# A change to a kernel

A Trainium2 kernel in Tile. Each change is traced through the code before it is run; then its result is given, and at the end why.

## The inputs

From the reference program:

~~~python
kernel_name = 'mk_hybrid_d2_jaxref_r8_92e97d'
~~~

The reference program's inputs, by name, type and shape:

~~~text
L0_attn_a_x_bld: float32 [2, 1024, 128]
L0_attn_a_Wq: float32 [128, 16, 64]
L0_attn_a_Wkv_down: float32 [128, 32]
L0_attn_a_Wk_up: float32 [32, 16, 64]
L0_attn_a_Wv_up: float32 [32, 16, 64]
L0_attn_a_Wout: float32 [16, 64, 128]
L0_attn_b_norm_w: float32 [128]
L0_attn_b_skip_w: float32 [256, 128]
L0_attn_b_in_w: float32 [256, 128]
L0_attn_b_conv_w: float32 [256, 4]
L0_attn_b_conv_b: float32 [256]
L0_attn_b_wd1: float32 [64, 256]
L0_attn_b_wd2: float32 [256, 64]
L0_attn_b_wd2_b: float32 [256]
L0_attn_b_wb: float32 [16, 256]
L0_attn_b_wc: float32 [16, 256]
L0_attn_b_A_log: float32 [256, 16]
L0_attn_b_W_D: float32 [256]
L0_attn_b_out_w: float32 [128, 256]
L0_ffn_W_fc: float32 [512, 128]
L0_ffn_W_proj: float32 [128, 512]
L1_attn_a_gamma: float32 [1, 1, 128]
L1_attn_a_beta: float32 [1, 1, 128]
L1_attn_a_w_qkv: float32 [128, 384]
L1_attn_a_w_out: float32 [128, 128]
L1_attn_a_b_out: float32 [128]
L1_attn_b_w_qkv: float32 [128, 384]
L1_attn_b_b_qkv: float32 [384]
L1_attn_b_w_proj: float32 [128, 128]
L1_attn_b_b_proj: float32 [128]
L1_ffn_Wg: float32 [8, 128, 512]
L1_ffn_Wu: float32 [8, 128, 512]
L1_ffn_Wd: float32 [8, 512, 128]
~~~

## The kernel

This version passes the check below. Parts that the changes do not touch are left out, as marked.

~~~python
from contextlib import ExitStack
import numpy as np
import concourse.bass as bass
import concourse.tile as tile
from concourse import mybir
from concourse._compat import with_exitstack
from concourse.masks import make_causal_mask, make_identity
F32 = mybir.dt.float32
BF16 = mybir.dt.bfloat16
AF = mybir.ActivationFunctionType
ALU = mybir.AluOpType
AX = mybir.AxisListType
ENG = mybir.EngineType
PSUM = bass.MemoryType.PSUM
ALL = {ENG.PE, ENG.DVE, ENG.Activation, ENG.Pool, ENG.SP}
P = 128
B = 2
L = 1024
D = 128
NT = B * L // P
TPB = L // P
EPS = 1e-5
class Ctx:
    def __init__(self, ctx, tc, dram):
        nc = tc.nc
        self.nc, self.tc, self.dram = nc, tc, dram
        self.const = ctx.enter_context(tc.tile_pool(name="const", bufs=1))
        self.small = ctx.enter_context(tc.tile_pool(name="small", bufs=4))
        self.x = self.const.tile([P, NT, D], F32, name="x_res")
        self.ident = self.const.tile([P, P], F32, name="ident")
        make_identity(nc, self.ident)
        self.eps = self.const.tile([P, 1], F32, name="eps")
        nc.vector.memset(self.eps, EPS)
    def load(self, name, src, shape, eng=None, pool=None):
        t = (pool or self.const).tile(shape, F32, name=name)
        (eng or self.nc.sync).dma_start(out=t, in_=src)
        return t
class StagedNorm:
    def __init__(self, g, src, nt, key):
        self.g, self.src, self.nt, self.key = g, src, nt, key
        self.mv = g.small.tile([P, nt, 2], F32, name=f"{key}_mv", bufs=2)
        self.rs = g.small.tile([P, nt], F32, name=f"{key}_rs", bufs=2)
    def stats(self, tiles):
        nc = self.g.nc
        for t in tiles:
            st = self.g.small.tile([P, 6], F32, name="ln_st")
            nc.vector.bn_stats(st, self.src[:, t, :])
            nc.vector.bn_aggr(self.mv[:, t, :], st)
    def root(self):
        self.g.nc.scalar.activation(self.rs, self.mv[:, :, 1], AF.Sqrt, bias=self.g.eps)
    def inverse(self):
        self.g.nc.vector.reciprocal(self.rs, self.rs)
    def apply(self, dst, tiles, eng=None):
        for t in tiles:
            (eng or self.g.nc.gpsimd).tensor_scalar(
                dst[:, t, :], self.src[:, t, :], self.mv[:, t, 0:1], self.rs[:, t : t + 1], ALU.subtract, ALU.mult
            )
def weave(main, side, rate):
    due = 0.0
    for _ in main:
        due += rate
        while due >= 1.0:
            next(side, None)
            due -= 1.0
def drain(steps):
    for _ in steps:
        pass
def transpose4(g, ps, src):
    for t in range(4):
        g.nc.tensor.transpose(ps[:, t, :], src[:, t, :], g.ident)
class LatentAttention:
    C, J, LD = 4, 4, 32
    def __init__(self, g, w, keep):
        self.g, self.w = g, w
        nc, C, J, LD = g.nc, self.C, self.J, self.LD
        self.wvo = keep.tile([P, C, D], F32, name="a0_wvo")
        self.mask = keep.tile([P, P], BF16, name="a0_mask")
        self.identb = keep.tile([P, P], BF16, name="a0_identb")
        nc.vector.tensor_copy(self.identb, g.ident)
        with g.tc.tile_pool(name="a0_mk", bufs=1) as mk:
            maskf = mk.tile([P, P], F32, name="a0_maskf")
            make_causal_mask(nc, maskf, mask_val=-3.0e38)
            nc.vector.tensor_copy(self.mask, maskf)
        self.addm = keep.tile([P, C, P], BF16, name="a0_addm")
        self.ones = keep.tile([P, C, LD], F32, name="a0_ones")
        nc.vector.memset(self.ones, 0.0)
        self.pick = keep.tile([P, C, P], F32, name="a0_pick")
        nc.vector.memset(self.pick, 0.0)
        for c in range(C):
            nc.vector.memset(self.ones[:, c, c::C], 1.0)
            for j in range(J):
                q = slice(32 * j, 32 * j + 32)
                first = 32 * j + 3 * c
                hot = g.small.tile([P, 1], F32, name="a0_hot")
                nc.vector.tensor_reduce(hot[q], g.ident[q, first : first + 3], AX.X, ALU.add)
                nc.vector.tensor_copy(self.addm[q, c, :], hot[q].to_broadcast([32, P]))
                nc.vector.tensor_copy(
                    self.pick[q, c, 32 * j : 32 * j + 32],
                    g.ident[q, 32 * j + c : 32 * j + c + 1].to_broadcast([32, LD]),
                )
    def project(self, pools):
        g, nc, C, J, LD = self.g, self.g.nc, self.C, self.J, self.LD
        self.qT = [p.tile([P, C, L], F32, name=f"a0_qT{b}") for b, p in enumerate(pools)]
        self.latT = [p.tile([P, L], F32, name=f"a0_latT{b}") for b, p in enumerate(pools)]
        self.lat = [p.tile([P, TPB, LD], F32, name=f"a0_lat{b}") for b, p in enumerate(pools)]
        self.nmT = [p.tile([P, L], BF16, name=f"a0_nmT{b}") for b, p in enumerate(pools)]
        with g.tc.tile_pool(name="a0_prep", bufs=1) as prep, g.tc.tile_pool(name="a0_pp", bufs=6, space=PSUM) as pp:
# ... lines 108 to 110 left out
            wc = prep.tile([P, 16 * LD], F32, name="a0_wc")
            wk4 = prep.tile([P, J, LD], F32, name="a0_wk4")
            for j in range(J):
                nc.gpsimd.tensor_copy(wk4[:, j, :], w["wkd"])
            psw = pp.tile([P, 512], F32, name="a0_ps")
            for h in range(16):
# ... lines 117 to 120 left out
            psv = pp.tile([P, C, D], F32, name="a0_ps")
# ... lines 122 to 127 left out
            for n in range(4):
                b, m = divmod(n, 2)
                cols = bass.ts(m, 512)
                u = prep.tile([P, 4, D], F32, name="a0_u", bufs=2)
                uT = prep.tile([P, 512], F32, name="a0_uT", bufs=2)
                ln = StagedNorm(g, g.x[:, 4 * n : 4 * n + 4, :], 4, "a0")
                ln.stats(range(4))
                ln.root()
                ln.inverse()
                ln.apply(u, range(4), nc.vector)
                pt = pp.tile([P, 4, P], F32, name="a0_ps")
                transpose4(g, pt, u)
                nc.vector.tensor_copy(uT, pt.rearrange("p a b -> p (a b)"))
                pl = pp.tile([P, 512], F32, name="a0_ps")
                nc.tensor.matmul(pl, wk4.rearrange("p a b -> p (a b)"), uT, start=True, stop=True)
                nc.scalar.copy(self.latT[b][:, cols], pl)
                plt = pp.tile([P, 4, LD], F32, name="a0_ps")
# ... lines 145 to 147 left out
                for c in range(C):
                    pq = pp.tile([P, 512], F32, name="a0_ps")
                    nc.tensor.matmul(pq, wc[:, bass.ts(c, P)], uT, start=True, stop=True)
                    if c % 2:
                        nc.scalar.copy(self.qT[b][:, c, cols], pq)
                    else:
                        nc.vector.tensor_copy(self.qT[b][:, c, cols], pq)
    def row_maxima(self, b, seq, ps, together):
        nc, C, J = self.g.nc, self.C, self.J
        qT, latT = self.qT[b], self.latT[b]
        nm = seq.tile([P, 2, TPB, C * J], F32, name="a0_nm")
        for i in range(TPB):
            nk = (i + 1) * P
            for c in range(C):
                for half, n0 in enumerate(range(0, nk, 512)):
                    n = min(nk - n0, 512)
                    last = n0 + n == nk
                    ss = [ps.tile([P, together, 512], F32, name="a0_s", tag="a0_s") for _ in range(J // together)]
                    for j in range(J):
                        quad = slice(32 * j, 32 * j + 32)
                        nc.tensor.matmul(
# ... lines 169 to 171 left out
                            start=True,
                            stop=not last,
                        )
                    if last:
# ... lines 176 to 191 left out
        terms = seq.tile([P, TPB, P], BF16, name="a0_terms")
        nc.gpsimd.memset(terms, 0.0)
        rest = nm[:, 0].rearrange("p i (c j) -> p i j c", c=C)
        for t in range(3):
            part = terms.rearrange("p i (j r) -> p i j r", j=J)[:, :, :, t : 3 * C : 3]
            nc.vector.tensor_copy(part, rest)
            if t < 2:
                left = seq.tile([P, TPB, J, C], F32, name=f"a0_left{t}")
                nc.vector.tensor_sub(left, rest, part)
                rest = left
        pt = ps.tile([P, TPB, P], BF16, name="a0_mt", tag="a0_s")
# ... lines 203 to 206 left out
    def attend(self, b, work, ps, ps_o):
        g, nc, C, J = self.g, self.g.nc, self.C, self.J
        qT, latT, lat, nmT = self.qT[b], self.latT[b], self.lat[b], self.nmT[b]
        for half in range(2):
            kbs = list(range(4 * half + 4))
            dT = ps_o.tile([P, 512], F32, name="a0_dT")
            oU = work.tile([P, C, 512], F32, name="a0_oU")
            oTs = {}
            def exponentials(c, kb):
                off = max(kb * P - half * 512, 0)
                q0 = half * 512 + off
                n = 512 - off
                ss = [ps.tile([P, 2, 512], F32, name="a0_st") for _ in range(2)]
                for j in range(J):
                    quad = slice(32 * j, 32 * j + 32)
                    nc.tensor.matmul(
                        ss[j // 2][:, j % 2, off:],
                        latT[quad, bass.ts(kb, P)],
                        qT[quad, c, q0 : q0 + n],
                        start=True,
                        stop=False,
                    )
                for j in range(J):
                    quad = slice(32 * j, 32 * j + 32)
                    nc.tensor.matmul(
                        ss[j // 2][:, j % 2, off:],
                        self.addm[quad, c, :],
                        nmT[quad, q0 : q0 + n],
                        start=False,
                        stop=True,
                    )
                pTs = []
                for s in ss:
                    pT = work.tile([P, 2, 512], F32, name="a0_pT", bufs=6)
                    nc.scalar.activation(pT[:, :, off:], s[:, :, off:], AF.Exp)
                    if kb * P >= half * 512:
                        diag = pT[:, :, off : off + P]
                        nc.gpsimd.affine_select(
                            out=diag,
                            in_=diag,
                            pattern=[[0, 2], [1, P]],
                            compare_op=ALU.is_ge,
                            fill=0.0,
                            base=0,
                            channel_multiplier=-1,
                        )
                    pTs.append(pT)
                return pTs, off
            def weigh(c, kb, pTs, off):
                if kb == 0:
                    oTs[c] = ps_o.tile([P, 512], F32, name="a0_oT")
                for j in range(J):
                    nc.tensor.matmul(
                        oTs[c][32 * j : 32 * j + 32, off:],
                        lat[:, kb, :],
                        pTs[j // 2][:, j % 2, off:],
                        start=(kb == 0),
                        stop=(kb == kbs[-1]),
                    )
                for j in range(J):
                    nc.tensor.matmul(
                        dT[32 * j : 32 * j + 32, off:],
                        self.ones[:, c, :],
                        pTs[j // 2][:, j % 2, off:],
                        start=(c == 0 and kb == 0),
                        stop=(c == C - 1 and kb == kbs[-1]),
                    )
                if kb == kbs[-1]:
                    nc.vector.tensor_copy(oU[:, c, :], oTs.pop(c))
            units = [(c, kb) for c in range(C) for kb in kbs]
            held = {}
            for step in range(len(units) + 1):
                if step < len(units):
                    held[step] = exponentials(*units[step])
                if step >= 1:
                    weigh(*units[step - 1], *held.pop(step - 1))
                yield
            rec = work.tile([P, 512], F32, name="a0_rec")
            nc.vector.reciprocal(rec, dT)
            yield
            for c in range(C):
                rr = ps.tile([P, 2, 512], F32, name="a0_st")
# ... lines 289 to 291 left out
            for i in range(4):
                pf = ps.tile([P, 2, 512], F32, name="a0_st")
# ... lines 294 to 300 left out
def _spikes(y):
    beta, one = np.float32(0.9), np.float32(1.0)
    mem, count = np.float32(0.0), 0
    for _ in range(5):
        reset = one if mem - one > 0 else np.float32(0.0)
        mem = beta * mem + y - reset * one
        count += int(mem - one > 0)
    return count
def _fires_from(count):
    low, high = (int(np.float32(v).view(np.int32)) for v in (0.0, 2.0))
    while high - low > 1:
        mid = (low + high) // 2
        if _spikes(np.int32(mid).view(np.float32)) >= count:
            high = mid
        else:
            low = mid
    return float(np.int32(high).view(np.float32))
SPIKES_AT = [_fires_from(count) for count in range(1, 6)]
def spiking_steps(g, w, chunks, work, bank):
    nc = g.nc
    FC = 4
    for n in chunks:
        xs = g.x[:, 4 * n : 4 * n + 4, :]
        u = work.tile([P, 4, D], F32, name="f0_u")
# ... lines 325 to 327 left out
        yield
        ln.inverse()
        ln.apply(u, range(4), nc.vector)
        yield
        pt = bank("f0_pt")
        transpose4(g, pt.rearrange("p (a b) -> p a b", a=4), u)
        uT = work.tile([P, 512], F32, name="f0_uT")
        nc.scalar.copy(uT, pt)
        yield
        hT = work.tile([P, FC, 512], F32, name="f0_hT")
        for fc in range(FC):
            ph = bank("f0_ph")
            nc.tensor.matmul(ph, w["wfcT"][:, bass.ts(fc, P)], uT, start=True, stop=True)
            r = work.tile([P, 512], F32, name="f0_r", bufs=2)
# ... lines 342 to 344 left out
        py = bank("f0_py")
# ... lines 346 to 355 left out
        cnt = work.tile([P, 512], F32, name="f0_cnt", bufs=2)
        nc.vector.tensor_scalar(cnt, py, SPIKES_AT[0], None, ALU.is_ge)
        for level in SPIKES_AT[1:]:
            c2 = work.tile([P, 512], F32, name="f0_cnt", bufs=2)
            nc.vector.scalar_tensor_tensor(c2, py, level, cnt, ALU.is_ge, ALU.add)
            cnt = c2
        xf = xs.rearrange("p a b -> p (a b)")
        nc.vector.scalar_tensor_tensor(xf, cnt, 1.0 / 5.0, xf, ALU.mult, ALU.add)
        yield
class StateConstants:
    def __init__(self, g, w, one):
        nc = g.nc
        EB, R, S = StateSpace.EB, StateSpace.R, StateSpace.S
        self.negA = one.tile([P, EB * R * S], F32, name="s_negA")
        nc.scalar.activation(self.negA, w["A_logT"], AF.Exp)
        nc.vector.tensor_scalar(self.negA, self.negA, -1.0, None, ALU.mult)
        self.fold = one.tile([P, S, 32], F32, name="s_fold")
        nc.vector.memset(self.fold, 0.0)
        byrow = one.tile([P, 8], F32, name="s_byrow")
        nc.vector.tensor_reduce(byrow, g.ident.rearrange("p (n i) -> p i n", i=8), AX.X, ALU.add)
        for s in range(S):
            nc.vector.tensor_copy(self.fold[:, s, 8 * s : 8 * s + 8], byrow)
        self.inw = one.tile([P, 4, 2 * P], F32, name="s_inw")
        nc.gpsimd.tensor_mul(self.inw, w["conv_row"], w["in_wT"].unsqueeze(1).to_broadcast([P, 4, 2 * P]))
class StateSpace:
    EB, R, S, N, CH = 2, 4, 4, 16, 512
    def __init__(self, g, w, b, shared, seq, dram):
        self.g, self.w, self.b, self.shared, self.seq, self.dram = g, w, b, shared, seq, dram
    def project(self, lhs, rows=P):
        pm = self.bank("s_pm")
        for k, (a, r) in enumerate(lhs):
            self.g.nc.tensor.matmul(pm[:rows], a, r, start=(k == 0), stop=(k == len(lhs) - 1))
        return pm[:rows]
    def prologue(self, work, bank):
        self.bank = bank
        g, w, nc, b, CH = self.g, self.w, self.g.nc, self.b, self.CH
        EB = self.EB
# ... lines 393 to 397 left out
        yield
        ln.inverse()
        mv, rs = ln.mv, ln.rs
        rr = g.small.tile([P, TPB], F32, name="s_rr", bufs=2)
# ... lines 402 to 406 left out
        u = work.tile([P, TPB, D], F32, name="s_u")
        un = work.tile([P, TPB, D], F32, name="s_un")
        xnT = work.tile([P, L + 3], F32, name="s_xnT")
        nc.vector.memset(xnT[:, 0:3], 0.0)
        for n, cols in chunks:
# ... lines 412 to 418 left out
            for t in range(4):
                nc.tensor.transpose(pt[:, t, :], un[:, 4 * n + t, :], g.ident)
            nc.vector.tensor_scalar(
                xnT[:, 3 + n * CH : 3 + n * CH + CH], pt.rearrange("p a b -> p (a b)"), w["norm_w"], None, ALU.mult
            )
        nc.gpsimd.tensor_add(xb, xb, u)
        yield
        gate = self.gate = self.seq.tile([P, EB, L], F32, name="s_gate")
        xc = self.xc = self.seq.tile([P, EB, L], F32, name="s_xc")
# ... lines 428 to 433 left out
        rT = work.tile([64, L], F32, name="s_rT")
        Bx = self.Bx = self.seq.tile([P, L], F32, name="s_Bx")
        Cx = self.Cx = self.seq.tile([P, L], F32, name="s_Cx")
# ... lines 437 to 442 left out
        steps = self.steps = [self.dram.tile([2, P, L], F32, name=f"s_steps{e}") for e in range(EB)]
        for e in range(EB):
            delta = work.tile([P, L], F32, name="s_delta")
            dtx = work.tile([P, L], F32, name="s_dtx")
            for n, cols in chunks:
                z, v, ln, rnd = [work.tile([P, CH], F32, name=name) for name in ("s_z", "s_v", "s_ln", "s_rnd")]
                pm = self.project([(w["wd2T"][:, bass.ts(e, P)], rT[:, cols])])
                nc.vector.tensor_scalar(z, pm, w["wd2_b"][:, e, :], None, ALU.add)
                nc.scalar.activation(v, z, AF.Abs)
                nc.scalar.activation(v, v, AF.Exp, scale=-1.0)
                yield
                nc.scalar.activation(ln, v, AF.Ln, bias=1.0)
                nc.vector.tensor_scalar(rnd, v, 1.0, 1.0, ALU.add, ALU.subtract)
                nc.vector.tensor_sub(rnd, v, rnd)
                if e == 0:
                    nc.vector.tensor_copy(Bx[:, cols], self.project(both("wb8T", cols)))
                nc.vector.tensor_add(ln, ln, rnd)
                nc.vector.scalar_tensor_tensor(delta[:, cols], z, 0.0, ln, ALU.max, ALU.add)
                nc.vector.tensor_mul(dtx[:, cols], delta[:, cols], xc[:, e, cols])
                yield
            nc.sync.dma_start(out=steps[e][0], in_=delta)
            nc.sync.dma_start(out=steps[e][1], in_=dtx)
            if e == 0:
                for n, cols in chunks:
# ... lines 467 to 472 left out
    def loop(self, work, bank):
        self.bank = bank
        g, w, nc, b, CH = self.g, self.w, self.g.nc, self.b, self.CH
        EB, R, S, N = self.EB, self.R, self.S, self.N
# ... lines 477 to 479 left out
        def load(e, s, r):
            pages = []
            a = work.tile([P, L], F32, name="s_a", bufs=4)
            h = work.tile([P, L], F32, name="s_h", bufs=8)
            for k, t in enumerate((a, h)):
                rows = self.steps[e][k, 32 * r + 8 * s : 32 * r + 8 * s + 8, :]
                nc.sync.dma_start(
                    out=t, in_=rows.unsqueeze(0).to_broadcast([N, 8, L])
                )
                pages.append(t)
            return pages
        def decay(t, a):
            e, s, r = tiles[t]
            k = (e * R + r) * S + s
            nc.scalar.activation(a, a, AF.Exp, scale=self.shared.negA[:, k : k + 1])
        def sums(e, s, hcs):
            if s == 0:
                self.py = [self.bank("s_py") for _ in range(2)]
            for n, cols in chunks:
                for r in range(R):
                    nc.tensor.matmul(
                        self.py[n][32 * r : 32 * r + 32, :],
                        self.shared.fold[:, s, :],
                        hcs[r][:, cols],
                        start=(s == 0),
                        stop=(s == S - 1),
                    )
        def finish(e):
            for n, cols in chunks:
                nc.vector.scalar_tensor_tensor(
                    yg[:, e, cols], self.xc[:, e, cols], w["W_D"][:, e, :], self.py[n], ALU.mult, ALU.add
                )
            nc.vector.tensor_mul(yg[:, e, :], yg[:, e, :], self.gate[:, e, :])
# ... lines 513 to 515 left out
        for t, (e, s, r) in enumerate(tiles):
            if t + 3 < len(tiles):
                ahead.append(load(*tiles[t + 3]))
            a, h = ahead.pop(0)
            if t + 1 < len(tiles):
                decay(t + 1, ahead[0][0])
            nc.vector.tensor_mul(h, h, self.Bx)
            nc.vector.tensor_tensor_scan(h, a, h, 0.0, ALU.mult, ALU.add)
            nc.vector.tensor_mul(h, h, self.Cx)
            hcs.append(h)
            if done is not None:
                sums(*done)
                if done[1] == S - 1:
# ... lines 529 to 536 left out
        for n, cols in chunks:
            po = self.bank("s_po").rearrange("p (a b) -> p a b", a=4)
            for t in range(4):
                for e in range(EB):
                    nc.tensor.matmul(
                        po[:, t, :],
                        yg[:, e, bass.ts(4 * n + t, P)],
                        w["out_wT"][:, e, :],
# ... lines 545 to 547 left out
            xn = g.x[:, b * TPB + 4 * n : b * TPB + 4 * n + 4, :]
            nc.vector.tensor_add(xn, xn, po)
            yield
def linear_steps(g, w, b, seq, bank):
    nc = g.nc
    H, HD = 4, 32
    xb = g.x[:, b * TPB : (b + 1) * TPB, :]
    chunks = [(n, bass.ts(n, 512)) for n in range(2)]
    u = seq.tile([P, TPB, D], F32, name="l_u")
    un = seq.tile([P, TPB, D], F32, name="l_un", tag="l_un")
    for src, dst in ((xb, u), (u, un)):
# ... lines 559 to 561 left out
        yield
        ln.inverse()
        ln.apply(dst, range(TPB), nc.vector)
        yield
    xnT = seq.tile([P, L], F32, name="l_xnT")
    for n, cols in chunks:
        pt = bank("l_pt")
        transpose4(g, pt.rearrange("p (a b) -> p a b", a=4), un[:, 4 * n : 4 * n + 4, :])
        nc.vector.tensor_scalar(xnT[:, cols], pt, w["gamma"], w["beta"], ALU.mult, ALU.add)
    nc.gpsimd.tensor_add(u, u, w["b_out1"].unsqueeze(1).to_broadcast([P, TPB, D]))
    yield
    def project(rows, cols):
        pm = bank("l_pm")
        nc.tensor.matmul(pm, w["w_qkv1"][:, rows], xnT[:, cols], start=True, stop=True)
        return pm
    kT = seq.tile([P, L], F32, name="l_kT", tag="l_kT")
    nmax = g.small.tile([P, 2], F32, name="l_nmax", bufs=2)
    den = g.small.tile([P, 2], F32, name="l_den", bufs=2)
# ... lines 580 to 584 left out
    for n, cols in chunks:
        nc.scalar.activation(kT[:, cols], pks[n], AF.Exp, bias=nmax[:, 0:1], accum_out=den[:, n : n + 1])
    nc.vector.tensor_add(den[:, 0:1], den[:, 0:1], den[:, 1:2])
    rec = g.small.tile([P, 1], F32, name="l_rec", bufs=2)
    nc.vector.reciprocal(rec, den[:, 0:1])
    yield
    v = seq.tile([P, TPB, P], F32, name="l_v")
# ... lines 592 to 599 left out
    k = seq.tile([P, TPB, P], F32, name="l_k", tag="l_un")
    for n, cols in chunks:
        pkt = bank("l_pkt").rearrange("p (a b) -> p a b", a=4)
        for t in range(4):
            nc.tensor.transpose(pkt[:, t, :], kT[:, bass.ts(4 * n + t, P)], g.ident)
        nc.vector.tensor_copy(k[:, 4 * n : 4 * n + 4, :], pkt)
    yield
    qT = seq.tile([P, L], F32, name="l_qT")
# ... lines 608 to 613 left out
    ctx = seq.tile([P, P], F32, name="l_ctx")
# ... lines 615 to 619 left out
    aT = seq.tile([P, L], F32, name="l_aT", tag="l_kT")
# ... lines 621 to 625 left out
    for n, cols in chunks:
        po = bank("l_po").rearrange("p (a b) -> p a b", a=4)
        for t in range(4):
            nc.tensor.matmul(po[:, t, :], aT[:, bass.ts(4 * n + t, P)], w["w_out1"], start=True, stop=True)
        un_ = u[:, 4 * n : 4 * n + 4, :]
        nc.vector.tensor_add(un_, un_, po)
        nc.gpsimd.tensor_add(xb[:, 4 * n : 4 * n + 4, :], xb[:, 4 * n : 4 * n + 4, :], un_)
        yield
def experts_ffn(g, w, chunks):
    with (
        g.tc.tile_pool(name="e_work", bufs=3) as work,
        g.tc.tile_pool(name="e_ps", bufs=3, space=PSUM) as ps,
        g.tc.tile_pool(name="e_ps_o", bufs=1, space=PSUM) as ps_o,
    ):
        for _ in expert_steps(g, w, chunks, work, ps, ps_o):
            pass
def expert_steps(g, w, chunks, work, ps, ps_o):
    nc = g.nc
    NE, FC = 8, 4
    bank = lambda name: ps.tile([P, 512], F32, name=name, tag=name)
    opened = {}
    def opening(n):
        xs = g.x[:, 4 * n : 4 * n + 4, :]
        ln = StagedNorm(g, xs, 4, "e")
        u = work.tile([P, 4, D], F32, name="e_u", bufs=1)
        ln.stats(range(4))
        yield
        ln.root()
        yield
        ln.inverse()
        ln.apply(u, range(4))
        yield
        pt = bank("e_pg").rearrange("p (a b) -> p a b", a=4)
        transpose4(g, pt, u)
        uT = work.tile([P, 512], F32, name="e_uT")
        nc.scalar.copy(uT, pt.rearrange("p a b -> p (a b)"))
        opened[n] = uT
        yield
    def products(n, e, fc):
        f = bass.ts(fc, P)
        pg, pu = bank("e_pg"), bank("e_pu")
        nc.tensor.matmul(pg, w["Wg"][:, e, f], opened[n], start=True, stop=True)
        nc.tensor.matmul(pu, w["Wu"][:, e, f], opened[n], start=True, stop=True)
        sg = work.tile([P, 512], F32, name="e_sg")
        nc.scalar.activation(sg, pg, AF.Silu)
        h = work.tile([P, 512], F32, name="e_h", bufs=3)
        nc.vector.tensor_mul(h, sg, pu)
        return h
    units = [(n, e, fc) for n in chunks for e in range(NE) for fc in range(FC)]
    side = opening(chunks[0]) if chunks else iter(())
    for _ in side:
        pass
    later = list(chunks[1:])
    po, held = None, None
    for i in range(len(units) + 1):
        if i % 32 == 26 and later:
            side = opening(later.pop(0))
        next(side, None)
        h = products(*units[i]) if i < len(units) else None
        if held is not None:
            n, e, fc, hp = held
            if e == 0 and fc == 0:
                po = ps_o.tile([P, 512], F32, name="e_po")
            last = e == NE - 1 and fc == FC - 1
            nc.tensor.matmul(po, w["Wd"][:, e, fc, :], hp, start=(e == 0 and fc == 0), stop=last)
            if last:
                oT = work.tile([P, 512], F32, name="e_oT", bufs=1)
                nc.scalar.copy(oT, po)
                pt = bank("e_pu").rearrange("p (a b) -> p a b", a=4)
                transpose4(g, pt, oT.rearrange("p (a b) -> p a b", a=4))
                xs = g.x[:, 4 * n : 4 * n + 4, :]
                nc.vector.tensor_add(xs, xs, pt)
        held = (*units[i], h) if i < len(units) else None
        yield
class ExpertStream:
    NE, FC = 8, 4
    def __init__(self, g, w, work, ps):
        self.g, self.w, self.work, self.ps = g, w, work, ps
        self.units, self.fresh, self.gated, self.ready, self.sums = [], [], [], [], []
    def tokens(self, chunk):
        return self.g.x[:, 2 * chunk : 2 * chunk + 2, :]
    def opening(self, chunk):
        g, nc = self.g, self.g.nc
        ln = StagedNorm(g, self.tokens(chunk), 2, "ex")
        u = self.work.tile([P, 2, D], F32, name="e_u", bufs=1)
        yield "dve", lambda: ln.stats(range(2))
        yield "act", ln.root
        yield "dve", ln.inverse
        yield "pool", lambda: ln.apply(u, range(2))
        def transposes():
            pt = self.ps.tile([P, 4, P], F32, name="e_pgu")
            for t in range(2):
                nc.tensor.transpose(pt[:, t, :], u[:, t, :], g.ident)
            uT = self.work.tile([P, 2 * P], F32, name="e_uT")
            nc.scalar.copy(uT, pt[:, 0:2, :].rearrange("p a b -> p (a b)"))
            self.units += [(chunk, e, fc, uT) for e in range(self.NE) for fc in range(self.FC)]
        yield "pe", transposes
    def products(self):
        nc, w = self.g.nc, self.w
        for _ in range(2):
            if self.units:
                chunk, e, fc, uT = self.units.pop(0)
                f = bass.ts(fc, P)
                pgu = self.ps.tile([P, 4, P], F32, name="e_pgu").rearrange("p (k a) b -> p k (a b)", k=2)
                for k, name in enumerate(("Wg", "Wu")):
                    nc.tensor.matmul(pgu[:, k, :], w[name][:, e, f], uT, start=True, stop=True)
                self.fresh.append((chunk, e, fc, pgu))
    def gates(self):
        nc = self.g.nc
        for chunk, e, fc, pgu in self.fresh:
            sg = self.work.tile([P, 2 * P], F32, name="e_sg", bufs=4)
            nc.scalar.activation(sg, pgu[:, 0, :], AF.Silu)
            self.gated.append((chunk, e, fc, pgu, sg))
        self.fresh = []
    def multiply(self):
        nc = self.g.nc
        for chunk, e, fc, pgu, sg in self.gated:
            h = self.work.tile([P, 2 * P], F32, name="e_h", bufs=6)
            nc.vector.tensor_mul(h, sg, pgu[:, 1, :])
            self.ready.append((chunk, e, fc, h))
        self.gated = []
    def outputs(self, po):
        nc = self.g.nc
        if self.ready:
            two, self.ready = self.ready[:2], self.ready[2:]
            for t in range(2):
                for k, (_, e, fc, h) in enumerate(two):
                    nc.tensor.matmul(
                        po[:, t, :], h[:, bass.ts(t, P)], self.w["Wd"][:, e, fc, :], start=(k == 0), stop=(k == 1)
                    )
            self.sums.append((two[0][0], po))
    def add(self):
        for chunk, po in self.sums:
            xt = self.tokens(chunk)
            self.g.nc.vector.tensor_add(xt, xt, po[:, 0:2, :])
        self.sums = []
def heads_and_experts(g, w, first, second):
    nc, tc = g.nc, g.tc
    J, K, HD, H = 4, 4, 8, 16
    scale = HD**-0.5
    with ExitStack() as es:
        pool = lambda name, bufs, **kw: es.enter_context(tc.tile_pool(name=name, bufs=bufs, **kw))
        one = pool("h_one", 1)
        seq = pool("h_seq", 2)
        work = pool("h_work", 2)
# ... lines 771 to 775 left out
        keep = one.tile([P, K], F32, name="h_keep")
        for k in range(K):
            nc.vector.tensor_reduce(
                keep[:, k : k + 1],
                g.ident.rearrange("p (j k d) -> p k j d", j=J, k=K)[:, k],
                AX.XY,
                ALU.add,
            )
        keep_b = one.tile([P, K], F32, name="h_keep_b")
        nc.vector.tensor_scalar(keep_b, keep, w["b_qk2"][:, 0:1], None, ALU.mult)
        vz = one.tile([P, TPB * J, K, K, HD], F32, name="h_vz")
        nc.gpsimd.memset(vz, 0.0)
        ex = ExpertStream(g, w, ework, ps_e)
        qzs, kTs, vs = {}, {}, {}
        def preparation(b):
            xb = g.x[:, b * TPB : (b + 1) * TPB, :]
            ln = StagedNorm(g, xb, TPB, "h")
            u = seq.tile([P, TPB, D], F32, name="h_u", bufs=1)
            uT = seq.tile([P, L], F32, name="h_uT", bufs=1)
            qzs[b] = seq.tile([P, K, L], F32, name="h_qz")
            kTs[b] = seq.tile([P, L], F32, name="h_kT")
            vs[b] = seq.tile([P, TPB, D], F32, name="h_v", bufs=1)
            for t in range(0, TPB, 2):
                yield "dve", lambda t=t: ln.stats((t, t + 1))
            yield "act", ln.root
            yield "dve", ln.inverse
            for t in range(0, TPB, 2):
                yield "pool", lambda t=t: ln.apply(u, (t, t + 1))
            def bias(t):
                nc.gpsimd.tensor_add(
                    xb[:, t : t + 4, :], xb[:, t : t + 4, :], w["b_proj2"].unsqueeze(1).to_broadcast([P, 4, D])
                )
            def transposes(n):
                pt = ps_e.tile([P, 4, P], F32, name="e_pgu")
                for t in range(4):
                    nc.tensor.transpose(pt[:, t, :], u[:, 4 * n + t, :], g.ident)
                nc.scalar.copy(uT[:, bass.ts(n, 512)], pt.rearrange("p a b -> p (a b)"))
            def query(n):
                cols = bass.ts(n, 512)
                pm = ps_e.tile([P, 4, P], F32, name="e_pgu").rearrange("p a b -> p (a b)")
                nc.tensor.matmul(pm, w["w_qkv2"][:, 0:P], uT[:, cols], start=True, stop=True)
                for k in range(K):
                    nc.scalar.activation(
                        qzs[b][:, k, cols], pm, AF.Identity, bias=keep_b[:, k : k + 1], scale=keep[:, k : k + 1]
                    )
            def key(n):
                cols = bass.ts(n, 512)
                pm = ps_e.tile([P, 4, P], F32, name="e_pgu").rearrange("p a b -> p (a b)")
                nc.tensor.matmul(pm, w["w_qkv2"][:, P : 2 * P], uT[:, cols], start=True, stop=True)
                nc.scalar.activation(kTs[b][:, cols], pm, AF.Identity, bias=w["b_qk2"][:, 1:2])
            def value(n):
                pv = ps_e.tile([P, 4, P], F32, name="e_pgu")
                for t in range(4):
                    nc.tensor.matmul(
                        pv[:, t, :], uT[:, bass.ts(4 * n + t, P)], w["w_qkv2"][:, 2 * P : 3 * P], start=True, stop=True
                    )
                nc.vector.tensor_add(
                    vs[b][:, 4 * n : 4 * n + 4, :], pv, w["b_v2"].unsqueeze(1).to_broadcast([P, 4, D])
                )
            for step in (transposes, key, query, value):
                for n in range(2):
                    yield "pe", lambda step=step, n=n: step(n)
            for t in (0, 4):
                yield "pool", lambda t=t: bias(t)
        def spread(b):
            v = vs[b].rearrange("p t (j k d) -> p (t j) k d", j=J, k=K)
            for k in range(K):
                nc.scalar.copy(vz[:, :, k, k, :], v[:, :, k, :])
        def products(b, qb, kb):
            s = ps_s.tile([P, J, 512], F32, name="h_s")
            for j in range(J):
                quad = slice(32 * j, 32 * j + 32)
                nc.tensor.matmul(
                    s[:, j, :].rearrange("p (k q) -> p k q", k=K),
                    kTs[b][quad, bass.ts(kb, P)],
                    qzs[b][quad, :, bass.ts(qb, P)],
                    start=True,
                    stop=True,
                )
            return s.rearrange("p j (k q) -> p (j k) q", k=K)
        def maxima(heads):
            m = work.tile([P, P], F32, name="h_m")
            nc.vector.tensor_reduce(m, heads.rearrange("p h q -> p q h"), AX.X, ALU.max)
            return m
        def exponentials(heads, m):
            e = work.tile([P, H, P], F32, name="h_e", bufs=4)
            nc.vector.tensor_sub(e, heads, m.unsqueeze(1).to_broadcast([P, H, P]))
            for half in range(2):
                eh = e[:, 8 * half : 8 * half + 8, :]
                nc.scalar.activation(eh, eh, AF.Exp, scale=scale)
            return e
        def lower(e):
            e2 = work.tile([P, 8, P], F32, name="h_e2", bufs=3)
            nc.sync.dma_start(out=e2, in_=e[:, 0:8, :])
            return e2
        def upper(e2, e):
            nc.gpsimd.dma_start(out=e2, in_=e[:, 8:16, :], accum_op=ALU.add)
        def denominators(e2):
            pd = ps_d.tile([P, 4, D], F32, name="h_pd")[:, 0, :]
            for k in range(8):
                nc.tensor.matmul(pd, g.ident, e2[:, k, :], start=(k == 0), stop=(k == 7))
            return pd
        def inverse(pd):
            r = work.tile([P, P], F32, name="h_r")
            nc.vector.reciprocal(r, pd)
            return r
        def normalize(e, r):
            a = work.tile([P, H, P], F32, name="h_a")
            nc.gpsimd.tensor_mul(a, e, r.unsqueeze(1).to_broadcast([P, H, P]))
            return a
        def weigh(kb, a, po):
            for k in range(K):
                for j in range(J):
                    nc.tensor.matmul(
                        po[32 * j : 32 * j + 32, :],
                        vz[:, kb * J + j, k].rearrange("p a d -> p (a d)"),
                        a[:, 4 * j + k, :],
                        start=(kb == 0 and k == 0),
                        stop=(kb == TPB - 1 and k == K - 1),
                    )
        side = [(2 * c + 2, ex.opening(c)) for c in second]
        side.insert(2, (0, preparation(1)))
        side = [(0, ex.opening(c)) for c in first[1:]] + side
        finished, current, head = 0, None, None
        def aside(place):
            nonlocal current, head
            while True:
                if head is None:
                    if current is None:
                        if not side or side[0][0] > finished or len(ex.units) > 8:
                            return False
                        current = side.pop(0)[1]
                    head = next(current, None)
                    if head is None:
                        current = None
                        continue
                break
            if head[0] != place:
                return False
            step, head = head[1], None
            step()
            return True
        blocks = [(b, qb, kb) for b in range(B) for qb in range(TPB) for kb in range(TPB)]
        n = len(blocks)
        with tc.manual_schedule(engines=ALL):
            for _, step in ex.opening(first[0]):
                step()
            for place, step in preparation(0):
                step()
                if place != "act":
                    po = ps_d.tile([P, 4, D], F32, name="h_pd")
                    ex.outputs(po)
                    ex.add()
                    ex.products()
                    ex.gates()
                    ex.multiply()
            spread(0)
            e_, e2_, d_, a_ = {}, {}, {}, {}
            oT = po = None
            for i in range(-1, n + 4):
                if i + 1 < n:
                    heads = products(*blocks[i + 1])
                r = inverse(d_.pop(i - 2)) if 0 <= i - 2 < n else None
                if ex.ready or oT is not None:
                    pd = ps_d.tile([P, 4, D], F32, name="h_pd")
                    ex.outputs(pd)
                    if oT is not None:
                        nc.tensor.matmul(pd[:, 2, :], oT, w["w_proj2"], start=True, stop=True)
                ex.multiply()
                if not aside("pe"):
                    ex.products()
                if i + 1 < n:
                    m = maxima(heads)
                ex.add()
                if oT is not None:
                    xt = g.x[:, finished, :]
                    nc.vector.tensor_add(xt, xt, pd[:, 2, :])
                    finished, oT = finished + 1, None
                aside("act")
                ex.gates()
                if i + 1 < n:
                    e_[i + 1] = exponentials(heads, m)
                    e2_[i + 1] = lower(e_[i + 1])
                aside("dve")
                if 0 <= i - 1 < n:
                    d_[i - 1] = denominators(e2_.pop(i - 1))
                if r is not None:
                    a_[i - 2] = normalize(e_.pop(i - 2), r)
                if 0 <= i < n:
                    upper(e2_[i], e_[i])
                aside("pool")
                if 0 <= i - 3 < n:
                    b, qb, kb = blocks[i - 3]
                    if kb == 0:
                        po = ps_o.tile([P, P], F32, name="h_po")
                    weigh(kb, a_.pop(i - 3), po)
                    if kb == TPB - 1:
                        oT = work.tile([P, P], F32, name="h_oT")
                        nc.scalar.copy(oT, po)
                        if qb == TPB - 1 and b + 1 < B:
                            spread(b + 1)
            while ex.units or ex.fresh or ex.gated or ex.ready or side or current:
                while any([aside(place) for place in ("dve", "act", "pool", "pe")]):
                    pass
                po = ps_d.tile([P, 4, D], F32, name="h_pd")
                ex.outputs(po)
                ex.add()
                ex.products()
                ex.gates()
                ex.multiply()
def first_layer(g, w, open_experts, load_expert):
    tc = g.tc
    def pool(stack, name, bufs, **kw):
        return stack.enter_context(tc.tile_pool(name=name, bufs=bufs, **kw))
    def banks(stack, name, bufs, **kw):
        ps = pool(stack, name, bufs, space=PSUM, **kw)
        return lambda tile_: ps.tile([P, 512], F32, name=tile_, tag=name)
    right = dict(side="right")
    ends, latents, spaces = ExitStack(), ExitStack(), ExitStack()
    latent = LatentAttention(g, w, pool(latents, "a0_keep", 1, **right))
    own = pool(latents, "a0_batch1", 1, **right)
    with ExitStack() as es:
        latent.project([pool(es, "a0_batch0", 1), own])
        with tc.tile_pool(name="a0_seq", bufs=1) as seq, tc.tile_pool(name="a0_ps_a", bufs=2, space=PSUM) as ps:
            drain(latent.row_maxima(0, seq, ps, 4))
        work = pool(es, "a0_work", 2)
# ... lines 1002 to 1008 left out
    def into_space(b, bank, **side):
        with tc.tile_pool(name=f"f{b}_work", bufs=1, **side) as work:
            yield from spiking_steps(g, w, [2 * b, 2 * b + 1], work, bank)
        with tc.tile_pool(name=f"s{b}_work", bufs=1, **side) as work:
            yield from space[b].prologue(work, bank)
    def out_of_space(b, bank, each_step=iter(()), **side):
        with tc.tile_pool(name=f"f{b}_work", bufs=1, **side) as work:
            for _ in spiking_steps(g, w, [2 * b, 2 * b + 1], work, bank):
                next(each_step, None)
                yield
        with tc.tile_pool(name="l_seq", bufs=1, **side) as work:
            yield from linear_steps(g, w, b, work, bank)
    def load_experts():
        for e in range(8):
            load_expert(e)
            yield
    with tc.manual_schedule(engines=ALL):
        with (
            tc.tile_pool(name="a0_seq", bufs=1, **right) as aseq,
            tc.tile_pool(name="a0_ps_a", bufs=3, space=PSUM, **right) as ps,
# ... lines 1029 to 1032 left out
        work = pool(latents, "a0_work", 1, **right)
        ps, ps_o = pool(latents, "a0_ps_b", 2, space=PSUM, **right), pool(latents, "a0_ps_o", 1, space=PSUM, **right)
        attend = latent.attend(1, work, ps, ps_o)
        with tc.tile_pool(name="s_work", bufs=1, reuse_waits="tile") as work:
# ... lines 1037 to 1040 left out
        with ExitStack() as es:
            bank0, bank1 = banks(es, "bank0", 3, **right), banks(es, "bank1", 3, **right)
            side = into_space(1, bank1, **right)
            weave(out_of_space(0, bank0, load_experts()), side, 1.2)
            drain(side)
        ework = pool(ends, "e_work", 2, **right)
        ps_e, ps_o = pool(ends, "e_ps", 2, space=PSUM, **right), pool(ends, "e_ps_o", 1, space=PSUM, **right)
        experts = expert_steps(g, w, [0, 1], ework, ps_e, ps_o)
        with tc.tile_pool(name="s_work", bufs=1, reuse_waits="tile") as work:
# ... lines 1050 to 1055 left out
def kernel_body(ctx: ExitStack, tc: tile.TileContext, d: dict, out: bass.AP):
# ... lines 1057 to 1059 left out
    for n in range(4):
        nc.sync.dma_start(out=g.x[:, 4 * n : 4 * n + 4, :], in_=xd[:, 4 * n : 4 * n + 4, :])
    w = {}
    layer0 = ExitStack()
    early = layer0.enter_context(tc.tile_pool(name="layer0", bufs=1))
# ... lines 1065 to 1078 left out
    def open_experts():
        experts = ctx.enter_context(tc.tile_pool(name="experts", bufs=1, side="right"))
        for name in ("Wg", "Wu"):
            w[name] = experts.tile([P, 8, 512], F32, name=name)
        w["Wd"] = experts.tile([P, 8, 4, D], F32, name="Wd")
    def load_expert(e):
        for name in ("Wg", "Wu"):
            nc.sync.dma_start(out=w[name][:, e, :], in_=d[name][e])
        nc.sync.dma_start(out=w["Wd"][:, e], in_=d["Wd"][e].rearrange("(c p) o -> p c o", p=P))
    first_layer(g, w, open_experts, load_expert)
    layer0.close()
# ... lines 1090 to 1093 left out
    for n in range(4):
        nc.sync.dma_start(out=od[:, 4 * n : 4 * n + 4, :], in_=g.x[:, 4 * n : 4 * n + 4, :])
def layouts(inputs):
    import numpy as np
    a = {k: np.asarray(v) for k, v in inputs.items()}
    A, S, F = "L0_attn_a_", "L0_attn_b_", "L0_ffn_"
    Q, M, E = "L1_attn_a_", "L1_attn_b_", "L1_ffn_"
# ... lines 1101 to 1136 left out
    }
    return {k: np.ascontiguousarray(v) for k, v in d.items()}
def kernel(**inputs):
    import concourse.bacc as _bacc
# ... lines 1141 to 1143 left out
    for name, a in layouts(inputs).items():
        arrays[f"in_{name}_dram"] = a
        args[name] = nc.dram_tensor(f"in_{name}_dram", a.shape, mybir.dt.from_np(a.dtype), kind="ExternalInput").ap()
    out = nc.dram_tensor("out_0_dram", (B * L, D), F32, kind="ExternalOutput").ap()
    with tile.TileContext(nc, schedule_with_timeline_sim=True) as tc:
        kernel_body(tc, args, out)
    r = _run(nc, [arrays], core_ids=[0])
    return r.results[0]["out_0_dram"].reshape(B, L, D)
~~~

## The check

Each version is built for the chip and then run in the instruction-level simulator with its race detector on. The run must end, and the outputs must be finite and agree with the reference within bounds. A version can fail by a data race, a semaphore race, a deadlock, NaN or inf, wrong values, a read of memory that it has not written, or a refusal by the build. The simulator fills memory that was never written with NaN and refuses most reads of bytes that still belong to an earlier tile. Tile gives a tile its slot at its first write; tiles of one tag take their slots in the order in which the code first writes them, while other ready work may be reordered; a deadlock over slots is found when the kernel is built.

## Change 1, to the kernel above

~~~diff
--- before.py
+++ after.py
@@ -858,31 +858,31 @@
             nc.vector.tensor_reduce(m, heads.rearrange("p h q -> p q h"), AX.X, ALU.max)
             return m
         def exponentials(heads, m):
-            e = work.tile([P, H, P], F32, name="h_e", bufs=4)
+            e = work.tile([P, H, P], F32, name="h_e", bufs=6)
+            e2 = work.tile([P, 8, P], F32, name="h_e2", bufs=3)
             nc.vector.tensor_sub(e, heads, m.unsqueeze(1).to_broadcast([P, H, P]))
+            nc.scalar.activation(e2[:, 0:4, :], e[:, 0:4, :], AF.Exp, scale=scale)
             for half in range(2):
                 eh = e[:, 8 * half : 8 * half + 8, :]
                 nc.scalar.activation(eh, eh, AF.Exp, scale=scale)
-            return e
-        def lower(e):
-            e2 = work.tile([P, 8, P], F32, name="h_e2", bufs=3)
-            nc.sync.dma_start(out=e2, in_=e[:, 0:8, :])
-            return e2
+            nc.sync.dma_start(out=e2[:, 4:8, :], in_=e[:, 4:8, :])
+            return e, e2
         def upper(e2, e):
             nc.gpsimd.dma_start(out=e2, in_=e[:, 8:16, :], accum_op=ALU.add)
+        def fold(e2):
+            nc.gpsimd.dma_start(out=e2[:, 0:4, :], in_=e2[:, 4:8, :], accum_op=ALU.add)
         def denominators(e2):
             pd = ps_d.tile([P, 4, D], F32, name="h_pd")[:, 0, :]
-            for k in range(8):
-                nc.tensor.matmul(pd, g.ident, e2[:, k, :], start=(k == 0), stop=(k == 7))
+            for k in range(4):
+                nc.tensor.matmul(pd, g.ident, e2[:, k, :], start=(k == 0), stop=(k == 3))
             return pd
         def inverse(pd):
             r = work.tile([P, P], F32, name="h_r")
             nc.vector.reciprocal(r, pd)
             return r
         def normalize(e, r):
-            a = work.tile([P, H, P], F32, name="h_a")
-            nc.gpsimd.tensor_mul(a, e, r.unsqueeze(1).to_broadcast([P, H, P]))
-            return a
+            nc.gpsimd.tensor_mul(e, e, r.unsqueeze(1).to_broadcast([P, H, P]))
+            return e
         def weigh(kb, a, po):
             for k in range(K):
                 for j in range(J):
@@ -932,10 +932,10 @@
             spread(0)
             e_, e2_, d_, a_ = {}, {}, {}, {}
             oT = po = None
-            for i in range(-1, n + 4):
+            for i in range(-1, n + 5):
                 if i + 1 < n:
                     heads = products(*blocks[i + 1])
-                r = inverse(d_.pop(i - 2)) if 0 <= i - 2 < n else None
+                r = inverse(d_.pop(i - 3)) if 0 <= i - 3 < n else None
                 if ex.ready or oT is not None:
                     pd = ps_d.tile([P, 4, D], F32, name="h_pd")
                     ex.outputs(pd)
@@ -953,22 +953,23 @@
                     finished, oT = finished + 1, None
                 aside("act")
                 ex.gates()
+                if 0 <= i - 2 < n:
+                    d_[i - 2] = denominators(e2_.pop(i - 2))
                 if i + 1 < n:
-                    e_[i + 1] = exponentials(heads, m)
-                    e2_[i + 1] = lower(e_[i + 1])
+                    e_[i + 1], e2_[i + 1] = exponentials(heads, m)
                 aside("dve")
-                if 0 <= i - 1 < n:
-                    d_[i - 1] = denominators(e2_.pop(i - 1))
                 if r is not None:
-                    a_[i - 2] = normalize(e_.pop(i - 2), r)
+                    a_[i - 3] = normalize(e_.pop(i - 3), r)
                 if 0 <= i < n:
                     upper(e2_[i], e_[i])
+                if 0 <= i - 1 < n:
+                    fold(e2_[i - 1])
                 aside("pool")
-                if 0 <= i - 3 < n:
-                    b, qb, kb = blocks[i - 3]
+                if 0 <= i - 4 < n:
+                    b, qb, kb = blocks[i - 4]
                     if kb == 0:
                         po = ps_o.tile([P, P], F32, name="h_po")
-                    weigh(kb, a_.pop(i - 3), po)
+                    weigh(kb, a_.pop(i - 4), po)
                     if kb == TPB - 1:
                         oT = work.tile([P, P], F32, name="h_oT")
                         nc.scalar.copy(oT, po)
~~~

### Trace

1. The hunks in order.
 - `exponentials`: `h_e` goes from 4 to 6 buffers. `e2` (`h_e2`, 3 buffers) is now made here. ScalarE writes `e2[:, 0:4]`, and a sync DMA writes `e2[:, 4:8]`.
 - `lower` is removed. `fold` is new: a GpSimd DMA accumulating `e2[:, 4:8]` into `e2[:, 0:4]`.
 - `denominators`: 4 matmuls instead of 8.
 - `normalize`: works in place in `e`; tag `h_a` is gone.
 - Loop: range to `n + 5`; `inverse` and `normalize` at block i-3, `denominators` at i-2 and moved before `exponentials`, `fold` at i-1, `weigh` at i-4.

2. Space. An `h_e` or `h_a` tile is 16 x 128 x 4 = 8 KiB per partition. Before: 4 + 2 tiles = 48 KiB. After: 6 tiles = 48 KiB. `h_e2` is unchanged at 3 x 4 KiB. Nothing grows.

3. Does an `h_e` slot return in time? Block t is first written in trip t-1 and last read by `weigh` in trip t+4. Block t+6 is written in trip t+5. Six tiles are live at most, so this closes.

4. Does an `h_e2` slot return in time? Block t is written in trip t-1, gets `upper` in trip t and `fold` in t+1, and is read by `denominators` in t+2. Block t+3 takes the slot in that same trip, but `d_[i - 2] = denominators(...)` now stands before `exponentials`. Three slots suffice with no cycle.

5. Are the sums right and ordered? `e2[:, 0:4]` holds heads 0-3 and `e2[:, 4:8]` holds heads 4-7. `upper` adds heads 8-15, and `fold` adds the second half onto the first. Four matmuls then sum all 16. The Trainium skill's DMA page warns that an accumulate beside another access of the same bytes must wait on the earlier DMA's semaphore. Every access here goes through tile `e2`, whose overlaps Tile tracks and waits for. Source and destination halves are disjoint. Accumulate is on GpSimd, as that page requires. The activation on `e[:, 0:4]` precedes the in-place one in the code, and Tile makes that overlapping write wait for the read, so it reads unexponentiated values.

6. In-place `normalize` of block i-3 in trip i: `upper` read `e[:, 8:16]` in trip i-3 and the sync DMA read `e[:, 4:8]` earlier still. Both are reads of the same tile, so the write waits for them. `e` is SBUF, legal for GpSimd.

7. PSUM `h_pd`: each trip runs `inverse` of the previous trip's tile, then the tile for `ex.outputs`, its adds, then `denominators`. The order of first writes and reads is as safe with one buffer as with more. The buffer count is in left-out lines, but this order needs only one.

8. The last trips: `inverse` and `normalize` of block n-1 fall in trip n+2, `weigh` in n+3, and the projection of `oT` in n+4, the last trip of `range(-1, n + 5)`. The tail closes.

9. What else depends on the lag? `finished` advances one trip after the last `weigh` of a query row, and `aside` tests `side[0][0] > finished or len(ex.units) > 8`. Query row q ends with block 8q+7. Before, `finished` became q+1 in trip 8q+11; now it is 8q+12. Does this later gate still let `preparation(1)` finish before its first use?

10. The side list is `first[1:]` openings, then two openings of `second`, then `preparation(1)` by `side.insert(2, (0, preparation(1)))`. The call giving `first` and `second` lies in left-out lines. If `second` begins 0, 1, the gates are 2 and 4. With three or more chunks in `first`, the passing version would already start preparation far too late (the 32-unit queues drain 2 per trip), so `first` has one or two; either way its units are gone by trip 19.

11. Old timeline, by hand.
 - `finished` = 2 in trip 19: opening 0 runs its stats in 19, root, inverse and apply in 20, transposes in 21, giving 32 units.
 - Two units leave per trip: 8 remain after trip 33, 4 after 35.
 - `finished` = 4 in trip 35: opening 1 stats in 35, the next three steps in 36 (2 units left), transposes in 37, making 34. Thirteen trips later, in 50, 8 remain and preparation starts.
 - Four "dve" stats in 50-53. Root, inverse and the first apply in 54; applies in 55-57.
 - One "pe" step per trip: transposes in 58 and 59, `key` in 60 and 61, `query(0)` in 62, `query(1)` in 63.
 - Block 64, `(1, 0, 0)`, is computed by `products(*blocks[i + 1])` at the top of trip 63. It reads `qzs[1]` columns 0-127, written by `query(0)` in 62. In the old version the write comes exactly one trip before the read.

12. New timeline.
 - `finished` = 2 in trip 20: transposes in 22, 8 units after 34, 4 after 36.
 - `finished` = 4 in trip 36: opening 1 stats in 36, next steps in 37, transposes in 38 with 34 units. After 39-51, 8 remain.
 - Preparation starts in 51: stats 51-54, root, inverse and first apply in 55, applies 56-58, transposes 59-60, `key` 61-62, `query(0)` 63.
 - In trip 63, `heads = products(*blocks[i + 1])` stands at the top, before `if not aside("pe")`. So the matmul with `qzs[b][quad, :, bass.ts(qb, P)]` for b = 1 is written in the code before any `scalar.activation` into `qzs[1]`.

13. Could something close that gap? `qzs[1]` is allocated when the generator starts in trip 51, so there is no missing key in the dictionary. Under `tc.manual_schedule(engines=ALL)` the loop's written order is what this schedule relies on. A dependency runs from an earlier write to a later read; at block 64 there is no earlier write of this tile. `h_qz` takes the pool's two buffers, so batch 1 does not reuse batch 0's tile. The read meets bytes that have not been written through this tile. `kTs[1]` is ready by trip 62, so the fault is `qzs[1]` alone.

14. Weighing. The new accumulate and the in-place multiply close in steps 5 and 6. The fault is the delayed gate: preparation of batch 1 slips one trip, and the query of block 64 is read before it is written. This is fixed by program order, so it occurs on every schedule, provided the left-out call passes `second` starting at 0, 1. The forecast is a read of unwritten memory.

Verdict before the run: it reads memory that it has not written, or goes out of bounds (chance of passing: 10 in 100).

### Result

The version read memory that it had not written, or went out of bounds.

~~~text
RuntimeError: Attempt to read data for sbuf tensor h_qz_10495 (id: 1445) accessed memory that's potentially conflicting with
  - s_xc_2733 (line 427, id: 264)
  - s_Bx_2807 (line 435, id: 266)
  - s_xc_5164 (line 427, id: 567)
~~~

## Trying a fix

Step 12 found this fault: `h_qz_10495` is the `qzs[1]` tile, read by block 64 in trip 63 before `query(0)` writes it. Ids 264, 266 and 567 are the earlier `s_xc` (line 427) and `s_Bx` (line 435) tiles whose bytes it took.

~~~diff
--- before.py
+++ after.py
@@ -903,5 +903,5 @@
                 if head is None:
                     if current is None:
-                        if not side or side[0][0] > finished or len(ex.units) > 8:
+                        if not side or side[0][0] > finished or len(ex.units) > 10:
                             return False
                         current = side.pop(0)[1]
~~~

With 34 units after trip 38, 10 remain after trip 50, so `preparation(1)` starts there and `query(0)` lands in trip 62, before block 64. The `finished` gates stay. Chunk order is kept, and no buffer grows. The write again comes one trip before the read, and this rests on the likely values of `first` and `second`. A second fault in the accumulating DMAs could still show, but their order closes in the trace. Chance of passing: 82 in 100.

The patched version passed the check.

The pass confirms that starting `preparation(1)` earlier is enough; it does not show the trips, nor was the patched version run on a chip. The patch cures the fault, since the write now precedes the read. The cause's block and trip, and the patch's limit of 10, rest on a guess at the left-out `first` and `second`. It gives up nothing of the change; index 1 in `side.insert(2, (0, preparation(1)))` is another place.

## Why change 1 failed

The rule is that a tile's first write must stand before its first read in the code: an ordering by dependencies can only make a read wait for a write already written. Before the change, only the trip count of the side work protected these lines, through `side[0][0] > finished or len(ex.units) > 8`; no dependency did.

By the code, the writer comes later in program order, so a chip would compute batch 1's first scores from leftover bytes (not run).

The trace in hindsight. Step 12 decided it, and the result settles the doubt of step 13, that no earlier write covers the read. One aside in step 10, "its units are gone by trip 19", was not counted out but holds: the first chunk's 32 units are issued before the loop, in the 19 steps of `preparation(0)` that are not "act", and a second chunk's are gone by trip 17. Steps 10 to 12 rested on a guess at `first` and `second`, which are left out. The patched version's pass agrees with their count, which gives one trip back, but does not prove the guess. The message names the tile `h_qz` but neither the block nor the trip. The trace named no second fault, and the patched version showed none in the check.

To carry over. When a change adds a trip of lag to a hand-scheduled pipeline whose side work is gated on progress, recount the trip in which each side product is first written against the trip that first reads it.
